# Ten looked-up tables instead of eight: four gathered sets per tile, lookups spread over the first two tiles, and layers 1 and 2 moved back to one PSUM bank each

A Trainium2 kernel in raw Bass, reviewed for correctness before it was run.

## The reference

~~~python
import numpy as np
import jax
import jax.numpy as jnp
def _softmax(x, axis=-1):
    return jax.nn.softmax(x, axis=axis)
def _gelu(x):
    return jax.nn.gelu(x, approximate=True)
def _silu(x):
    return jax.nn.silu(x)
def _sigmoid(x):
    return jax.nn.sigmoid(x)
def _layernorm(x, axis=-1, eps=1e-05):
    m = jnp.mean(x, axis=axis, keepdims=True)
    v = jnp.var(x, axis=axis, keepdims=True)
    return (x - m) / jnp.sqrt(v + eps)
def _scatter_add(tgt, idx, src, axis=0):
    return tgt.at[idx].add(src)
def _segment_sum(src, seg, n):
    return jax.ops.segment_sum(src, seg, n)
kernel_name = 'mk_dlrm_tower_d1_rec_r8_5f7763'
def setup_inputs(seed: int=0):
    np.random.seed(seed)
    _w = jnp.asarray
    def _rec_inputs():
        import jax
        import jax.numpy as jnp
        _tk = jax.random.key(seed)
        ids = jnp.stack([jax.random.randint(jax.random.fold_in(_tk, 200 + f), (512,), 0, v, jnp.int32) for f, v in enumerate([125000, 12500, 1000, 12500, 1000, 12500, 12500, 12500, 1000, 1000, 12500, 12500, 12500, 12500, 1000, 1000, 1250, 1250, 1250, 1000, 1000, 1250, 1000, 1000, 1000, 1000])], axis=1)
        tbl_0 = 0.05 * jax.random.normal(jax.random.fold_in(_tk, 500 + 0), (125000, 128), jnp.float32)
        tbl_1 = 0.05 * jax.random.normal(jax.random.fold_in(_tk, 500 + 1), (12500, 128), jnp.float32)
        tbl_2 = 0.05 * jax.random.normal(jax.random.fold_in(_tk, 500 + 2), (1000, 128), jnp.float32)
        tbl_3 = 0.05 * jax.random.normal(jax.random.fold_in(_tk, 500 + 3), (12500, 128), jnp.float32)
        tbl_4 = 0.05 * jax.random.normal(jax.random.fold_in(_tk, 500 + 4), (1000, 128), jnp.float32)
        tbl_5 = 0.05 * jax.random.normal(jax.random.fold_in(_tk, 500 + 5), (12500, 128), jnp.float32)
        tbl_6 = 0.05 * jax.random.normal(jax.random.fold_in(_tk, 500 + 6), (12500, 128), jnp.float32)
        tbl_7 = 0.05 * jax.random.normal(jax.random.fold_in(_tk, 500 + 7), (12500, 128), jnp.float32)
        tbl_8 = 0.05 * jax.random.normal(jax.random.fold_in(_tk, 500 + 8), (1000, 128), jnp.float32)
        tbl_9 = 0.05 * jax.random.normal(jax.random.fold_in(_tk, 500 + 9), (1000, 128), jnp.float32)
        tbl_10 = 0.05 * jax.random.normal(jax.random.fold_in(_tk, 500 + 10), (12500, 128), jnp.float32)
        tbl_11 = 0.05 * jax.random.normal(jax.random.fold_in(_tk, 500 + 11), (12500, 128), jnp.float32)
        tbl_12 = 0.05 * jax.random.normal(jax.random.fold_in(_tk, 500 + 12), (12500, 128), jnp.float32)
        tbl_13 = 0.05 * jax.random.normal(jax.random.fold_in(_tk, 500 + 13), (12500, 128), jnp.float32)
        tbl_14 = 0.05 * jax.random.normal(jax.random.fold_in(_tk, 500 + 14), (1000, 128), jnp.float32)
        tbl_15 = 0.05 * jax.random.normal(jax.random.fold_in(_tk, 500 + 15), (1000, 128), jnp.float32)
        tbl_16 = 0.05 * jax.random.normal(jax.random.fold_in(_tk, 500 + 16), (1250, 128), jnp.float32)
        tbl_17 = 0.05 * jax.random.normal(jax.random.fold_in(_tk, 500 + 17), (1250, 128), jnp.float32)
        tbl_18 = 0.05 * jax.random.normal(jax.random.fold_in(_tk, 500 + 18), (1250, 128), jnp.float32)
        tbl_19 = 0.05 * jax.random.normal(jax.random.fold_in(_tk, 500 + 19), (1000, 128), jnp.float32)
        tbl_20 = 0.05 * jax.random.normal(jax.random.fold_in(_tk, 500 + 20), (1000, 128), jnp.float32)
        tbl_21 = 0.05 * jax.random.normal(jax.random.fold_in(_tk, 500 + 21), (1250, 128), jnp.float32)
        tbl_22 = 0.05 * jax.random.normal(jax.random.fold_in(_tk, 500 + 22), (1000, 128), jnp.float32)
        tbl_23 = 0.05 * jax.random.normal(jax.random.fold_in(_tk, 500 + 23), (1000, 128), jnp.float32)
        tbl_24 = 0.05 * jax.random.normal(jax.random.fold_in(_tk, 500 + 24), (1000, 128), jnp.float32)
        tbl_25 = 0.05 * jax.random.normal(jax.random.fold_in(_tk, 500 + 25), (1000, 128), jnp.float32)
        _rk = jax.random.fold_in(_tk, 7)
        r_dense = -0.000520686 + 1.00062 * jax.random.normal(jax.random.fold_in(_rk, 101), (512, 128), jnp.float32)
        W_top1 = 0.0456912 * jax.random.normal(jax.random.fold_in(_tk, 801), (479, 512), jnp.float32)
        W_top2 = 0.0441942 * jax.random.normal(jax.random.fold_in(_tk, 802), (512, 256), jnp.float32)
        W_top3 = 0.0625 * jax.random.normal(jax.random.fold_in(_tk, 803), (256, 1), jnp.float32)
        b_top1 = jnp.zeros((512,), jnp.float32)
        b_top2 = jnp.zeros((256,), jnp.float32)
        return (r_dense, ids, tbl_0, tbl_1, tbl_2, tbl_3, tbl_4, tbl_5, tbl_6, tbl_7, tbl_8, tbl_9, tbl_10, tbl_11, tbl_12, tbl_13, tbl_14, tbl_15, tbl_16, tbl_17, tbl_18, tbl_19, tbl_20, tbl_21, tbl_22, tbl_23, tbl_24, tbl_25, W_top1, b_top1, W_top2, b_top2, W_top3)
    r_dense, ids, tbl_0, tbl_1, tbl_2, tbl_3, tbl_4, tbl_5, tbl_6, tbl_7, tbl_8, tbl_9, tbl_10, tbl_11, tbl_12, tbl_13, tbl_14, tbl_15, tbl_16, tbl_17, tbl_18, tbl_19, tbl_20, tbl_21, tbl_22, tbl_23, tbl_24, tbl_25, W_top1, b_top1, W_top2, b_top2, W_top3 = _rec_inputs()
    def _L0_rec_setup():
        import jax, jax.numpy as jnp
        import numpy as np
        B, NUM_EMBS, D = (2048, 26, 128)
        key = jax.random.key(seed)
        k1, k2 = jax.random.split(key)
        dense = jax.random.normal(k1, (B, D), dtype=jnp.float32)
        embs = jax.random.normal(k2, (B, NUM_EMBS, D), dtype=jnp.float32)
        return {'dense': dense, 'embs': embs}
    _L0_rec_all = _L0_rec_setup()
    _L0_rec_in = {k: v for k, v in _L0_rec_all.items() if k in ()}
    del _L0_rec_all
    return {'r_dense': r_dense, 'ids': ids, 'tbl_0': tbl_0, 'tbl_1': tbl_1, 'tbl_2': tbl_2, 'tbl_3': tbl_3, 'tbl_4': tbl_4, 'tbl_5': tbl_5, 'tbl_6': tbl_6, 'tbl_7': tbl_7, 'tbl_8': tbl_8, 'tbl_9': tbl_9, 'tbl_10': tbl_10, 'tbl_11': tbl_11, 'tbl_12': tbl_12, 'tbl_13': tbl_13, 'tbl_14': tbl_14, 'tbl_15': tbl_15, 'tbl_16': tbl_16, 'tbl_17': tbl_17, 'tbl_18': tbl_18, 'tbl_19': tbl_19, 'tbl_20': tbl_20, 'tbl_21': tbl_21, 'tbl_22': tbl_22, 'tbl_23': tbl_23, 'tbl_24': tbl_24, 'tbl_25': tbl_25, 'W_top1': W_top1, 'b_top1': b_top1, 'W_top2': W_top2, 'b_top2': b_top2, 'W_top3': W_top3}
def reference(r_dense, ids, tbl_0, tbl_1, tbl_2, tbl_3, tbl_4, tbl_5, tbl_6, tbl_7, tbl_8, tbl_9, tbl_10, tbl_11, tbl_12, tbl_13, tbl_14, tbl_15, tbl_16, tbl_17, tbl_18, tbl_19, tbl_20, tbl_21, tbl_22, tbl_23, tbl_24, tbl_25, W_top1, b_top1, W_top2, b_top2, W_top3):
    import jax
    import jax.numpy as jnp
    def _L0_rec_ref(dense, embs):
        import jax, jax.numpy as jnp
        import numpy as np
        B, NUM_EMBS, D = (2048, 26, 128)
        T = jnp.concatenate([dense[:, None, :], embs], axis=1)
        N = T.shape[1]
        Z = jnp.einsum('bnd,bmd->bnm', T, T)
        iu0, iu1 = jnp.triu_indices(N, k=1)
        return Z[:, iu0, iu1]
    e = jnp.stack([tbl_0[ids[:, 0]], tbl_1[ids[:, 1]], tbl_2[ids[:, 2]], tbl_3[ids[:, 3]], tbl_4[ids[:, 4]], tbl_5[ids[:, 5]], tbl_6[ids[:, 6]], tbl_7[ids[:, 7]], tbl_8[ids[:, 8]], tbl_9[ids[:, 9]], tbl_10[ids[:, 10]], tbl_11[ids[:, 11]], tbl_12[ids[:, 12]], tbl_13[ids[:, 13]], tbl_14[ids[:, 14]], tbl_15[ids[:, 15]], tbl_16[ids[:, 16]], tbl_17[ids[:, 17]], tbl_18[ids[:, 18]], tbl_19[ids[:, 19]], tbl_20[ids[:, 20]], tbl_21[ids[:, 21]], tbl_22[ids[:, 22]], tbl_23[ids[:, 23]], tbl_24[ids[:, 24]], tbl_25[ids[:, 25]]], axis=1)
    z = _L0_rec_ref(r_dense, e)
    z = z.reshape(z.shape[0], -1)
    h = jnp.concatenate([z, r_dense], axis=1)
    h = jnp.maximum(h @ W_top1 + b_top1, 0.0)
    h = jnp.maximum(h @ W_top2 + b_top2, 0.0)
    y = h @ W_top3
    return y
_drawn_inputs = setup_inputs
def setup_inputs(seed=0):
    import zlib
    import numpy as np
    out = dict(_drawn_inputs(seed))
    spreads = {'b_top1': (0.0, 0.1), 'b_top2': (0.0, 0.1)}
    factors = {}
    for name, (base, spread) in spreads.items():
        noise = np.random.default_rng([zlib.crc32(name.encode()), seed]).standard_normal(out[name].shape)
        drawn = base * np.exp(spread * noise) if base else spread * noise
        out[name] = jnp.asarray(drawn.astype(out[name].dtype))
    for name, factor in factors.items():
        out[name] = (out[name] * factor).astype(out[name].dtype)
    return out
~~~

## The kernel before

This version passed the check below.

~~~python
import concourse.bass as bass
from concourse import mybir
from contextlib import ExitStack
BATCH = 512
TABLES = 26
DIM = 128
VECTORS = TABLES + 1
HIDDEN1, HIDDEN2 = 512, 256
PAIRS = VECTORS * (VECTORS - 1) // 2
TILE = 128
TILES = BATCH // TILE
QUADS = 4
QUAD = 32
GROUPS = TILE // QUADS
HALF = GROUPS // 2
HALF_CYCLE = (VECTORS - 1) // 2
FOLDED = HALF_CYCLE + 1
SLABS = -(-FOLDED // QUADS)
K1 = SLABS + 1
CHUNKS1, CHUNKS2 = HIDDEN1 // 128, HIDDEN2 // 128
ROWS = [125000, 12500, 1000, 12500, 1000, 12500, 12500, 12500, 1000, 1000, 12500, 12500, 12500, 12500,
        1000, 1000, 1250, 1250, 1250, 1000, 1000, 1250, 1000, 1000, 1000, 1000]
EARLY, LATE = 3, 5
LOOKUPS = EARLY + LATE
LOOKED_UP = [f for f in range(TABLES) if ROWS[f] == min(ROWS)][:LOOKUPS]
GATHERED = [f for f in range(TABLES) if f not in LOOKED_UP]
NG = len(GATHERED)
LOAD_AHEAD = 3
CHUNKS = 8
TABLE_PARTS = min(ROWS) // CHUNKS
ORDER = [0] + [f + 1 for f in LOOKED_UP + GATHERED]
KEPT = 1 + LOOKUPS
GROUP = 4
SETS = [list(range(a, min(a + GROUP, NG))) for a in range(0, NG, GROUP)]
LATE_SETS = [list(range(a, min(a + GROUP, LATE))) for a in range(0, LATE, GROUP)]
ACT_SETS, DVE_SETS = (len(SETS) + 1) // 2, len(SETS) // 2
ID_CUT = GROUP * (len(SETS) // 2)
ID_PARTS = [(0, ID_CUT), (ID_CUT, NG)]
OPENING = [("look", 0), ("look", 1), ("turn", 0), ("look", 2), ("turn", 1), ("look", 3), ("turn", 2), ("turn", 3),
           ("look", 4), ("turn", 4), ("turn", 5), ("look", 5), ("turn", 6), ("gram", 0)] + \
          [("look", i) for i in range(6, LOOKUPS)]
assert sorted(i for step, i in OPENING if step == "look") == list(range(LOOKUPS))
assert sorted(i for step, i in OPENING if step == "turn") == list(range(len(SETS) + len(LATE_SETS)))
def first_sample(i):
    return 0 if i < EARLY else TILE
assert len(SETS) == 5, "the steps of a tile are laid out for five sets"
def slab_columns(s):
    return (FOLDED - s + QUADS - 1) // QUADS
def build(nc, dense, ids, lookup_ids, late_ids, row_ids, tables, w1, w2, b2, w3, keep_low, y):
    fp32, fp32r, i32 = mybir.dt.float32, mybir.dt.float32r, mybir.dt.int32
    ALU = mybir.AluOpType
    ACT = mybir.ActivationFunctionType
    with ExitStack() as ctx:
        def sb(name, shape, dt=fp32):
            return ctx.enter_context(nc.sbuf_tensor(name, shape, dt))
        def ps(name, shape):
            return ctx.enter_context(nc.psum_tensor(name, shape, fp32))
        def sem(name):
            return ctx.enter_context(nc.semaphore(name))
        identity = sb("identity", [128, 128])
        id_part = [sb(f"id_part{h}", [TILE, b - a], i32) for h, (a, b) in enumerate(ID_PARTS)]
        dense_rows = sb("dense_rows", [TILE, TILES, DIM])
        row_ids_sb = sb("row_ids_sb", [TABLE_PARTS, CHUNKS])
        table_sb = [sb(f"table_sb{i}", [TABLE_PARTS, CHUNKS, DIM]) for i in range(LOOKUPS)]
        ids_sb = [sb(f"ids_sb{i}", [TABLE_PARTS, BATCH], i32) for i in range(LOOKUPS)]
        high = [sb(f"high{i}", [TABLE_PARTS, CHUNKS, DIM], fp32r) for i in range(2)]
        low = [sb(f"low{i}", [TABLE_PARTS, CHUNKS, DIM], fp32r) for i in range(2)]
        onehot = [sb(f"onehot{i}", [TABLE_PARTS, CHUNKS, BATCH], fp32r) for i in range(2)]
        late_id_sb = sb("late_id_sb", [TILE, LATE], i32)
        late_rows = sb("late_rows", [TILE, LATE, DIM])
        rows = sb("rows", [TILE, NG, DIM])
        kept = sb("kept", [DIM, KEPT, BATCH])
        vectors = sb("vectors", [DIM, TILE, VECTORS])
        folded = sb("folded", [128, FOLDED, GROUPS])
        pairs = sb("pairs", [128, SLABS, TILE])
        keep_low_sb = sb("keep_low_sb", [128, FOLDED - 1], i32)
        w1_sb = sb("w1_sb", [128, K1, HIDDEN1])
        w2_sb = sb("w2_sb", [128, CHUNKS1, HIDDEN2])
        b2_sb = sb("b2_sb", [128, CHUNKS2])
        w3_sb = sb("w3_sb", [128, CHUNKS2])
        h1 = sb("h1", [128, CHUNKS1, TILE])
        h2 = sb("h2", [128, CHUNKS2, TILE])
        y_sb = sb("y_sb", [1, BATCH])
        turned = [ps(f"turned{i}", [DIM, GROUP, TILE]) for i in range(2)]
        gram = ps("gram", [128, 2, HALF, 32])
        kept_ps = [ps(f"kept_ps{i}", [DIM, BATCH]) for i in range(2)]
        h1_ps = ps("h1_ps", [128, 4, TILE])
        h2_ps = ps("h2_ps", [128, 4, TILE])
        layer1_ps = [h1_ps[:, c, :] for c in range(CHUNKS1 - 1)] + [kept_ps[0][:, 0:TILE]]
        layer2_ps = [h2_ps[:, c, :] for c in range(CHUNKS2 - 1)] + [kept_ps[1][:, 0:TILE]]
        layer1_last_ps = [h1_ps[:, 0, :], turned[0][:, 0, :], turned[1][:, 0, :], kept_ps[0][:, 0:TILE]]
        y_ps = h2_ps[0:1, CHUNKS2, :]
        s_ids = [sem(f"s_ids{h}") for h in range(2)]
        s_dense = sem("s_dense")
        s_mask = sem("s_mask")
        s_w1 = sem("s_w1")
        s_w2 = sem("s_w2")
        s_b2 = sem("s_b2")
        s_w3 = sem("s_w3")
        s_out = sem("s_out")
        s_gathered = [sem(f"s_gathered{k}") for k in range(len(SETS))]
        s_identity = sem("s_identity")
        s_pairs_init = sem("s_pairs_init")
        s_gram_zero = sem("s_gram_zero")
        s_row_ids = sem("s_row_ids")
        s_late_ids = sem("s_late_ids")
        s_late_gathered = [sem(f"s_late_gathered{j}") for j in range(len(LATE_SETS))]
        s_late_turned = sem("s_late_turned")
        s_late_act = sem("s_late_act")
        s_late_dve = sem("s_late_dve")
        s_table = [sem(f"s_table{i}") for i in range(LOOKUPS)]
        s_lookup_ids = [sem(f"s_lookup_ids{i}") for i in range(LOOKUPS)]
        s_high = sem("s_high")
        s_low = sem("s_low")
        s_onehot = sem("s_onehot")
        s_kept_ps = sem("s_kept_ps")
        s_kept = sem("s_kept")
        s_turned = sem("s_turned")
        s_vec_act = sem("s_vec_act")
        s_vec_dve = sem("s_vec_dve")
        s_vec_kept = sem("s_vec_kept")
        s_gram = sem("s_gram")
        s_far = sem("s_far")
        s_folded = sem("s_folded")
        s_pairs_act = sem("s_pairs_act")
        s_pairs_dve = sem("s_pairs_dve")
        s_h1_ps = sem("s_h1_ps")
        s_h1_last_ps = sem("s_h1_last_ps")
        s_h1 = sem("s_h1")
        s_h2_ps = sem("s_h2_ps")
        s_h2 = sem("s_h2")
        s_y_ps = sem("s_y_ps")
        s_y = sem("s_y")
        block = ctx.enter_context(nc.Block())
        @block.sync
        def _(sp):
            def load_ids_of_tile0(h):
                a, b = ID_PARTS[h]
                sp.dma_start(id_part[h][:], ids[0, :, a:b]).then_inc(s_ids[h], 16)
            def load_table(i):
                a = first_sample(i)
                sp.dma_start(table_sb[i][:], tables[LOOKED_UP[i]].rearrange("(p c) d -> p c d", c=CHUNKS))\
                  .then_inc(s_table[i], 16)
                sp.dma_start(ids_sb[i][:, a:], lookup_ids[i:i + 1, a:].partition_broadcast(TABLE_PARTS)
                             .rearrange("p o b -> p (o b)")).then_inc(s_lookup_ids[i], 16)
            load_ids_of_tile0(0)
            load_table(0)
            sp.dma_start(row_ids_sb[:], row_ids).then_inc(s_row_ids, 16)
            load_ids_of_tile0(1)
            sp.dma_start(late_id_sb[:], late_ids).then_inc(s_late_ids, 16)
            for i in range(1, LOOKUPS):
                if LOAD_AHEAD <= i < LOAD_AHEAD + 3:
                    sp.wait_ge(s_low, i - LOAD_AHEAD + 1)
                load_table(i)
            sp.dma_start(keep_low_sb[:], keep_low).then_inc(s_mask, 16)
            with sp.Fori(1, TILES) as t:
                for h, (a, b) in enumerate(ID_PARTS):
                    sp.wait_ge(s_ids[h], 16)
                    for k, members in enumerate(SETS):
                        if a <= members[0] < b:
                            sp.wait_ge(s_gathered[k], t * (16 * len(members)))
                    sp.dma_start(id_part[h][:], ids[bass.ds(t, 1), :, a:b].rearrange("o p f -> (o p) f"))\
                      .then_inc(s_ids[h], 16)
            sp.wait_ge(s_y, TILES)
            sp.dma_start(y.rearrange("b o -> o b"), y_sb[:]).then_inc(s_out, 16)
            sp.wait_ge(s_out, 16)
        @block.gpsimd
        def _(pool):
            pool.memset(identity[:], 0.0).then_inc(s_identity, 1)
            pool.wait_ge(s_identity, 1)
            pool.affine_select(out=identity[:], in_=identity[:], compare_op=ALU.not_equal, fill=1.0, base=0,
                               pattern=[[-1, 128]], channel_multiplier=1).then_inc(s_identity, 1)
            pool.memset(pairs[:], 0.0).then_inc(s_pairs_init, 1)
            pool.wait_ge(s_pairs_init, 1)
            pool.affine_select(out=pairs[:, 0, :], in_=pairs[:, 0, :], compare_op=ALU.not_equal, fill=1.0,
                               base=-VECTORS, pattern=[[0, TILE]], channel_multiplier=1).then_inc(s_pairs_init, 1)
            def gather_tile(t, first):
                for h, (a, b) in enumerate(ID_PARTS):
                    pool.wait_ge(s_ids[h], t * 16 + 16)
                    for k, members in enumerate(SETS):
                        if not a <= members[0] < b:
                            continue
                        if not first:
                            turned_before = pool.snap(t * len(SETS) + (k + 1 - len(SETS)))
                            pool.wait_ge(s_pairs_init, 2)
                            pool.wait_ge(s_turned, turned_before)
                        for g in members:
                            pool.indirect_dma_start(rows[:, g, :], None, tables[GATHERED[g]],
                                                    bass.IndirectOffsetOnAxis(id_part[h][:, g - a:g - a + 1], 0))\
                                .then_inc(s_gathered[k], 16)
            gather_tile(0, first=True)
            pool.wait_ge(s_late_ids, 16)
            for j, members in enumerate(LATE_SETS):
                for g in members:
                    pool.indirect_dma_start(late_rows[:, g, :], None, tables[LOOKED_UP[EARLY + g]],
                                            bass.IndirectOffsetOnAxis(late_id_sb[:, g:g + 1], 0))\
                        .then_inc(s_late_gathered[j], 16)
            with pool.Fori(1, TILES) as t:
                gather_tile(t, first=False)
        @block.tensor
        def _(pe):
            def turn_set(t, k, first):
                members = SETS[k]
                pe.wait_ge(s_gathered[k], t * (16 * len(members)) + 16 * len(members))
                evacuated, per_tile = (s_vec_dve, DVE_SETS) if k % 2 else (s_vec_act, ACT_SETS)
                if not first or k >= 2:
                    pe.wait_ge(evacuated, t * per_tile + k // 2)
                for i, g in enumerate(members):
                    last = pe.transpose(turned[k % 2][:, i, :], rows[:, g, :], identity[:])
                last.then_inc(s_turned, 1)
            def turn_late(j):
                pe.wait_ge(s_late_gathered[j], 16 * len(LATE_SETS[j]))
                n = len(SETS) + j
                pe.wait_ge(s_vec_dve if n % 2 else s_vec_act, DVE_SETS if n % 2 else ACT_SETS)
                if j >= 2:
                    pe.wait_ge(s_late_dve if n % 2 else s_late_act, j // 2)
                for i, g in enumerate(LATE_SETS[j]):
                    last = pe.transpose(turned[n % 2][:, i, :], late_rows[:, g, :], identity[:])
                last.then_inc(s_late_turned, 1)
            def pairs_ready(t, h):
                pe.wait_ge(s_pairs_act, 2 * t + (h + 1))
                pe.wait_ge(s_pairs_dve, 2 * t + (h + 1))
            def layer1(t):
                pairs_ready(t, 1)
                for c in range(CHUNKS1):
                    for k in range(SLABS):
                        pe.matmul(layer1_ps[c], w1_sb[:, k, c * 128:c * 128 + 128], pairs[:, k, :],
                                  start=(k == 0), stop=False)
                    last = pe.matmul(layer1_ps[c], w1_sb[:, SLABS, c * 128:c * 128 + 128],
                                     kept[:, 0, bass.ds(t * TILE, TILE)], start=False, stop=True)
                    if c >= CHUNKS1 - 2:
                        last.then_inc(s_h1_ps, 1)
            def layer1_last(t):
                outs = [layer1_last_ps[c] for c in range(CHUNKS1)]
                pe.wait_ge(s_vec_act, TILES * ACT_SETS)
                pe.wait_ge(s_vec_dve, TILES * DVE_SETS)
                for c in range(CHUNKS1):
                    pe.matmul(outs[c], w1_sb[:, SLABS, c * 128:c * 128 + 128],
                              kept[:, 0, t * TILE:t * TILE + TILE], start=True, stop=False)
                pairs_ready(t, 1)
                for c in range(CHUNKS1):
                    for k in range(SLABS):
                        last = pe.matmul(outs[c], w1_sb[:, k, c * 128:c * 128 + 128], pairs[:, k, :],
                                         start=False, stop=(k == SLABS - 1))
                    last.then_inc(s_h1_last_ps, 1)
            def layer2(t, last_tile=False):
                if not last_tile:
                    pe.wait_ge(s_h1, 2 * t + 1)
                for c in range(CHUNKS2):
                    for k in range(CHUNKS1):
                        if last_tile and c == 0:
                            pe.wait_ge(s_h1, 2 * t + (k + 1))
                        elif c == 0 and k == CHUNKS1 - 1:
                            pe.wait_ge(s_h1, 2 * t + 2)
                        last = pe.matmul(layer2_ps[c], w2_sb[:, k, c * 128:c * 128 + 128], h1[:, k, :],
                                         start=(k == 0), stop=(k == CHUNKS1 - 1))
                    last.then_inc(s_h2_ps, 1)
            def layer3(t):
                for k in range(CHUNKS2):
                    pe.wait_ge(s_h2, CHUNKS2 * t + (k + 1))
                    last = pe.matmul(y_ps, w3_sb[:, k:k + 1], h2[:, k, :], start=(k == 0), stop=(k == CHUNKS2 - 1))
                last.then_inc(s_y_ps, 1)
            def gram_tile(t, first):
                pe.wait_ge(s_vec_act, t * ACT_SETS + ACT_SETS)
                pe.wait_ge(s_vec_dve, t * DVE_SETS + DVE_SETS)
                pe.wait_ge(s_vec_kept, t + 1)
                if first:
                    pe.wait_ge(s_late_act, sum((len(SETS) + j) % 2 == 0 for j in range(len(LATE_SETS))))
                    pe.wait_ge(s_late_dve, sum((len(SETS) + j) % 2 == 1 for j in range(len(LATE_SETS))))
                for g in range(GROUPS):
                    if not first and g % HALF == 0:
                        pe.wait_ge(s_folded, 2 * t + (g // HALF - 1))
                    for q in range(QUADS):
                        v = vectors[:, q * GROUPS + g, :]
                        last = pe.matmul(gram[q * QUAD:q * QUAD + VECTORS, g // HALF, g % HALF, 0:VECTORS], v, v,
                                         start=True, stop=True)
                    if g % HALF == HALF - 1:
                        last.then_inc(s_gram, 1)
            pe.wait_ge(s_identity, 2)
            pe.wait_ge(s_dense, 16)
            for j in range(TILES):
                last = pe.transpose(kept_ps[0][:, j * TILE:j * TILE + TILE], dense_rows[:, j, :], identity[:])
            last.then_inc(s_kept_ps, 1)
            def look_up(i):
                pe.wait_ge(s_high, i + 1)
                pe.wait_ge(s_low, i + 1)
                if i >= 1:
                    pe.wait_ge(s_kept, i)
                a = first_sample(i)
                out = kept_ps[(i + 1) % 2][:, a:]
                for c in range(CHUNKS):
                    pe.wait_ge(s_onehot, CHUNKS * i + c + 1)
                    pe.matmul(out, high[i % 2][:, c, :], onehot[i % 2][:, c, a:], start=(c == 0), stop=False)
                    last = pe.matmul(out, low[i % 2][:, c, :], onehot[i % 2][:, c, a:],
                                     start=False, stop=(c == CHUNKS - 1))
                last.then_inc(s_kept_ps, 1)
            for step, i in OPENING:
                if step == "look":
                    look_up(i)
                elif step == "turn" and i < len(SETS):
                    turn_set(0, i, first=True)
                elif step == "turn":
                    turn_late(i - len(SETS))
                else:
                    pe.wait_ge(s_gram_zero, 1)
                    gram_tile(0, first=True)
            pe.wait_ge(s_kept, KEPT)
            pe.wait_ge(s_w1, 16)
            pe.wait_ge(s_w2, 16)
            pe.wait_ge(s_w3, 16)
            with pe.Fori(1, TILES) as t:
                turn_set(t, 0, first=False)
                turn_set(t, 1, first=False)
                layer1(t - 1)
                turn_set(t, 2, first=False)
                layer2(t - 1)
                turn_set(t, 3, first=False)
                layer3(t - 1)
                turn_set(t, 4, first=False)
                gram_tile(t, first=False)
            layer1_last(TILES - 1)
            layer2(TILES - 1, last_tile=True)
            layer3(TILES - 1)
        def set_columns(k):
            a = KEPT + SETS[k][0]
            return vectors[:, :, a:a + len(SETS[k])].rearrange("p b v -> p v b")
        def late_columns(j):
            a = 1 + EARLY + LATE_SETS[j][0]
            return vectors[:, :, a:a + len(LATE_SETS[j])].rearrange("p b v -> p v b")
        def move(copy, s, q, h):
            n, a = slab_columns(s), h * HALF
            return copy(pairs[s * QUAD:s * QUAD + VECTORS, 0:n, q * GROUPS + a:q * GROUPS + a + HALF],
                        folded[q * QUAD:q * QUAD + VECTORS, s:FOLDED:QUADS, a:a + HALF])
        ACT_MOVES = [(s, q) for s in range(QUADS) for q in (0, 1)]
        DVE_MOVES = [(s, q) for s in range(QUADS) for q in (2, 3)]
        @block.scalar
        def _(act):
            act.dma_start(dense_rows[:], dense.rearrange("(j p) d -> p j d", p=TILE)).then_inc(s_dense, 16)
            def take_set(t, k):
                act.wait_ge(s_turned, t * len(SETS) + k + 1)
                act.copy(set_columns(k), turned[0][:, 0:len(SETS[k]), :]).then_inc(s_vec_act, 1)
            def take_kept(t, first):
                if not first:
                    act.wait_ge(s_gram, 2 * t)
                n = 1 + EARLY if first else KEPT
                act.copy(vectors[:, :, 0:n].rearrange("p b v -> p v b"),
                         kept[:, 0:n, bass.ds(t * TILE, TILE)]).then_inc(s_vec_kept, 1)
            def move_pairs(t, first):
                if not first:
                    act.wait_ge(s_h1_ps, 2 * t)
                for h in range(2):
                    act.wait_ge(s_folded, 2 * t + (h + 1))
                    for s, q in ACT_MOVES:
                        last = move(act.copy, s, q, h)
                    last.then_inc(s_pairs_act, 1)
            def relu1(t):
                last = CHUNKS1 - 1
                act.wait_ge(s_h1_ps, 2 * t + 1)
                act.activation(h1[:, 0:last, :], h1_ps[:, 0:last, :], ACT.Relu).then_inc(s_h1, 1)
                act.wait_ge(s_h1_ps, 2 * t + 2)
                act.activation(h1[:, last, :], layer1_ps[last], ACT.Relu).then_inc(s_h1, 1)
            def relu2(t):
                for c in range(CHUNKS2):
                    act.wait_ge(s_h2_ps, CHUNKS2 * t + (c + 1))
                    act.activation(h2[:, c, :], layer2_ps[c], ACT.Relu, bias=b2_sb[:, c:c + 1]).then_inc(s_h2, 1)
            def split_high(i):
                act.wait_ge(s_table[i], 16)
                if i >= 2:
                    act.wait_ge(s_kept_ps, i)
                act.copy(high[i % 2][:], table_sb[i][:]).then_inc(s_high, 1)
            def keep(v):
                act.wait_ge(s_kept_ps, v + 1)
                a = first_sample(v - 1)
                act.copy(kept[:, v, a:], kept_ps[v % 2][:, a:]).then_inc(s_kept, 1)
            split_high(0)
            split_high(1)
            keep(0)
            for step, i in OPENING:
                if step == "look":
                    keep(i + 1)
                    if i + 2 < LOOKUPS:
                        split_high(i + 2)
                    if i == EARLY - 1:
                        act.wait_ge(s_kept, 1 + EARLY)
                        take_kept(0, first=True)
                elif step == "turn" and i % 2 == 0:
                    if i < len(SETS):
                        take_set(0, i)
                    else:
                        j = i - len(SETS)
                        act.wait_ge(s_late_turned, j + 1)
                        act.copy(late_columns(j), turned[0][:, 0:len(LATE_SETS[j]), :]).then_inc(s_late_act, 1)
                elif step == "gram":
                    act.dma_start(w1_sb[:], w1).then_inc(s_w1, 16)
                    act.dma_start(w2_sb[:], w2.rearrange("(k p) n -> p k n", p=128)).then_inc(s_w2, 16)
                    act.dma_start(b2_sb[:], b2).then_inc(s_b2, 16)
                    act.dma_start(w3_sb[:], w3).then_inc(s_w3, 16)
                    act.wait_ge(s_pairs_init, 2)
                    move_pairs(0, first=True)
            act.wait_ge(s_kept, KEPT)
            act.wait_ge(s_b2, 16)
            with act.Fori(1, TILES) as t:
                take_kept(t, first=False)
                take_set(t, 0)
                relu1(t - 1)
                take_set(t, 2)
                relu2(t - 1)
                take_set(t, 4)
                move_pairs(t, first=False)
            for c in range(CHUNKS1):
                act.wait_ge(s_h1_last_ps, c + 1)
                act.activation(h1[:, c, :], layer1_last_ps[c], ACT.Relu).then_inc(s_h1, 1)
            relu2(TILES - 1)
        @block.vector
        def _(dve):
            dve.memset(gram[:], 0.0).then_inc(s_gram_zero, 1)
            def take_set(t, k):
                dve.wait_ge(s_turned, t * len(SETS) + k + 1)
                dve.tensor_copy(set_columns(k), turned[1][:, 0:len(SETS[k]), :]).then_inc(s_vec_dve, 1)
            def fold(t, h, first):
                dve.wait_ge(s_gram, 2 * t + (h + 1))
                if not first:
                    dve.wait_ge(s_pairs_act, 2 * t)
                half = folded[:, :, h * HALF:h * HALF + HALF]
                columns = gram[:, h].rearrange("p g c -> p c g")
                dve.tensor_copy(half, columns[:, HALF_CYCLE:VECTORS]).then_inc(s_far, 1)
                dve.wait_ge(s_mask, 16)
                dve.wait_ge(s_far, 2 * t + (h + 1))
                dve.copy_predicated(half[:, 0:HALF_CYCLE],
                                    keep_low_sb[:].unsqueeze(2).to_broadcast([128, HALF_CYCLE, HALF]),
                                    columns[:, 0:HALF_CYCLE]).then_inc(s_folded, 1)
            def move_pairs(t, h, first):
                dve.wait_ge(s_folded, 2 * t + (h + 1))
                if not first:
                    dve.wait_ge(s_h1_ps, 2 * t)
                for s, q in DVE_MOVES:
                    last = move(dve.tensor_copy, s, q, h)
                last.then_inc(s_pairs_dve, 1)
            def take_y(t):
                dve.wait_ge(s_y_ps, t + 1)
                dve.tensor_copy(y_sb[:, bass.ds(t * TILE, TILE)], y_ps).then_inc(s_y, 1)
            def split_low(i):
                dve.wait_ge(s_high, i + 1)
                if i >= 2:
                    dve.wait_ge(s_kept_ps, i)
                dve.tensor_tensor(low[i % 2][:], table_sb[i][:], high[i % 2][:].bitcast(fp32), ALU.subtract)\
                   .then_inc(s_low, 1)
            def one_hot(i):
                dve.wait_ge(s_lookup_ids[i], 16)
                a = first_sample(i)
                for c in range(CHUNKS):
                    dve.tensor_scalar(onehot[i % 2][:, c, a:], ids_sb[i][:, a:], row_ids_sb[:, c:c + 1], None,
                                      ALU.is_equal).then_inc(s_onehot, 1)
            dve.wait_ge(s_row_ids, 16)
            for step, i in OPENING:
                if step == "look":
                    split_low(i)
                    one_hot(i)
                elif step == "turn" and i % 2 == 1:
                    if i < len(SETS):
                        take_set(0, i)
                    else:
                        j = i - len(SETS)
                        dve.wait_ge(s_late_turned, j + 1)
                        dve.tensor_copy(late_columns(j), turned[1][:, 0:len(LATE_SETS[j]), :])\
                           .then_inc(s_late_dve, 1)
                elif step == "gram":
                    dve.wait_ge(s_pairs_init, 2)
                    for h in range(2):
                        fold(0, h, first=True)
                        move_pairs(0, h, first=True)
            with dve.Fori(1, TILES) as t:
                take_set(t, 1)
                take_set(t, 3)
                take_y(t - 1)
                for h in range(2):
                    fold(t, h, first=False)
                    move_pairs(t, h, first=False)
            take_y(TILES - 1)
def kernel(**inputs):
    import numpy as np
    import concourse.bacc as bacc
    from concourse.bass_utils import run_bass_kernel_spmd
    w_top1 = np.asarray(inputs["W_top1"])
    w1 = np.zeros((128, K1, HIDDEN1), w_top1.dtype)
    keep_low = np.zeros((128, HALF_CYCLE), np.int32)
    for c in range(FOLDED):
        s, k = c % QUADS, c // QUADS
        for n in range(VECTORS):
            for m in (c, c + HALF_CYCLE):
                if c == HALF_CYCLE and m == c:
                    continue
                if 1 <= (m - n) % VECTORS <= HALF_CYCLE:
                    a, b = sorted((ORDER[n], ORDER[m]))
                    w1[s * QUAD + n, k] = w_top1[a * VECTORS - a * (a + 1) // 2 + b - a - 1]
                    if m == c:
                        for q in range(QUADS):
                            keep_low[q * QUAD + n, c] = 1
    w1[VECTORS, 0] = np.asarray(inputs["b_top1"])
    w1[:, SLABS] = w_top1[PAIRS:]
    arrays = {
        "dense": np.asarray(inputs["r_dense"]),
        "ids": np.ascontiguousarray(np.asarray(inputs["ids"])[:, GATHERED].reshape(TILES, TILE, NG)),
        "lookup_ids": np.ascontiguousarray(np.asarray(inputs["ids"])[:, LOOKED_UP].T),
        "late_ids": np.ascontiguousarray(np.asarray(inputs["ids"])[:TILE, LOOKED_UP[EARLY:]]),
        "row_ids": np.arange(TABLE_PARTS * CHUNKS, dtype=np.float32).reshape(TABLE_PARTS, CHUNKS),
        "w1": w1,
        "w2": np.asarray(inputs["W_top2"]),
        "b2": np.ascontiguousarray(np.asarray(inputs["b_top2"]).reshape(CHUNKS2, 128).T),
        "w3": np.ascontiguousarray(np.asarray(inputs["W_top3"]).reshape(CHUNKS2, 128).T),
        "keep_low": keep_low,
    }
    for f in range(TABLES):
        arrays[f"table{f}"] = np.asarray(inputs[f"tbl_{f}"])
    nc = bacc.Bacc("TRN2", target_bir_lowering=False, num_devices=1)
    ins = {n: nc.dram_tensor(n, a.shape, mybir.dt.from_np(a.dtype), kind="ExternalInput").ap()
           for n, a in arrays.items()}
    y = nc.dram_tensor("y", (BATCH, 1), mybir.dt.float32, kind="ExternalOutput").ap()
    build(nc, ins["dense"], ins["ids"], ins["lookup_ids"], ins["late_ids"], ins["row_ids"], [ins[f"table{f}"] for f in range(TABLES)],
          ins["w1"], ins["w2"], ins["b2"], ins["w3"], ins["keep_low"], y)
    return run_bass_kernel_spmd(nc, [arrays], core_ids=[0]).results[0]["y"]
~~~

## The change

Two more small tables are served by one-hot matmuls, so each tile after tile 0 gathers 16 tables in four even sets and transposes fewer rows. The seven late lookups fill samples 128 onwards, and tile 0 fetches those tables by row gathers. The remaining lookups are interleaved with tile 1's transposes and tile 0's dense layers, so tile 1 is unrolled and the loop runs from tile 2. Because the lookups now hold both `kept_ps` banks during tile 1, layers 1 and 2 write all their chunks to `h1_ps` and `h2_ps`, with one increment per layer; only the last tile keeps its split over several banks.

~~~diff
--- before.py
+++ after.py
@@ -19,9 +19,9 @@
 K1 = SLABS + 1
 CHUNKS1, CHUNKS2 = HIDDEN1 // 128, HIDDEN2 // 128
 ROWS = [125000, 12500, 1000, 12500, 1000, 12500, 12500, 12500, 1000, 1000, 12500, 12500, 12500, 12500,
         1000, 1000, 1250, 1250, 1250, 1000, 1000, 1250, 1000, 1000, 1000, 1000]
-EARLY, LATE = 3, 5
+EARLY, LATE = 3, 7
 LOOKUPS = EARLY + LATE
 LOOKED_UP = [f for f in range(TABLES) if ROWS[f] == min(ROWS)][:LOOKUPS]
 GATHERED = [f for f in range(TABLES) if f not in LOOKED_UP]
 NG = len(GATHERED)
@@ -35,16 +35,20 @@
 LATE_SETS = [list(range(a, min(a + GROUP, LATE))) for a in range(0, LATE, GROUP)]
 ACT_SETS, DVE_SETS = (len(SETS) + 1) // 2, len(SETS) // 2
 ID_CUT = GROUP * (len(SETS) // 2)
 ID_PARTS = [(0, ID_CUT), (ID_CUT, NG)]
-OPENING = [("look", 0), ("look", 1), ("turn", 0), ("look", 2), ("turn", 1), ("look", 3), ("turn", 2), ("turn", 3),
-           ("look", 4), ("turn", 4), ("turn", 5), ("look", 5), ("turn", 6), ("gram", 0)] + \
-          [("look", i) for i in range(6, LOOKUPS)]
-assert sorted(i for step, i in OPENING if step == "look") == list(range(LOOKUPS))
-assert sorted(i for step, i in OPENING if step == "turn") == list(range(len(SETS) + len(LATE_SETS)))
+TILE_STEPS = [("turn", 0), ("turn", 1), ("layer1", 0), ("turn", 2), ("layer2", 0), ("turn", 3), ("layer3", 0),
+              ("gram", 0)]
+FIRST_STEPS = [("look", 0), ("look", 1), ("turn", 0), ("look", 2), ("turn", 1), ("look", 3), ("turn", 2),
+               ("turn", 3), ("late", 0), ("look", 4), ("late", 1), ("gram", 0)]
+SECOND_STEPS = [("look", 5), ("turn", 0), ("turn", 1), ("look", 6), ("layer1", 0), ("turn", 2), ("look", 7),
+                ("layer2", 0), ("turn", 3), ("layer3", 0), ("look", 8), ("look", 9), ("gram", 0)]
+assert [i for step, i in FIRST_STEPS + SECOND_STEPS if step == "look"] == list(range(LOOKUPS))
+assert [i for step, i in FIRST_STEPS if step == "late"] == list(range(len(LATE_SETS)))
+for steps in (TILE_STEPS, FIRST_STEPS, SECOND_STEPS):
+    assert [i for step, i in steps if step == "turn"] == list(range(len(SETS)))
 def first_sample(i):
     return 0 if i < EARLY else TILE
-assert len(SETS) == 5, "the steps of a tile are laid out for five sets"
 def slab_columns(s):
     return (FOLDED - s + QUADS - 1) // QUADS
 def build(nc, dense, ids, lookup_ids, late_ids, row_ids, tables, w1, w2, b2, w3, keep_low, y):
     fp32, fp32r, i32 = mybir.dt.float32, mybir.dt.float32r, mybir.dt.int32
@@ -85,11 +89,10 @@
         gram = ps("gram", [128, 2, HALF, 32])
         kept_ps = [ps(f"kept_ps{i}", [DIM, BATCH]) for i in range(2)]
         h1_ps = ps("h1_ps", [128, 4, TILE])
         h2_ps = ps("h2_ps", [128, 4, TILE])
-        layer1_ps = [h1_ps[:, c, :] for c in range(CHUNKS1 - 1)] + [kept_ps[0][:, 0:TILE]]
-        layer2_ps = [h2_ps[:, c, :] for c in range(CHUNKS2 - 1)] + [kept_ps[1][:, 0:TILE]]
         layer1_last_ps = [h1_ps[:, 0, :], turned[0][:, 0, :], turned[1][:, 0, :], kept_ps[0][:, 0:TILE]]
+        layer2_last_ps = [h2_ps[:, 0, :], kept_ps[1][:, 0:TILE]]
         y_ps = h2_ps[0:1, CHUNKS2, :]
         s_ids = [sem(f"s_ids{h}") for h in range(2)]
         s_dense = sem("s_dense")
         s_mask = sem("s_mask")
@@ -125,8 +128,9 @@
         s_pairs_act = sem("s_pairs_act")
         s_pairs_dve = sem("s_pairs_dve")
         s_h1_ps = sem("s_h1_ps")
         s_h1_last_ps = sem("s_h1_last_ps")
+        s_h2_last_ps = sem("s_h2_last_ps")
         s_h1 = sem("s_h1")
         s_h2_ps = sem("s_h2_ps")
         s_h2 = sem("s_h2")
         s_y_ps = sem("s_y_ps")
@@ -223,14 +227,13 @@
             def layer1(t):
                 pairs_ready(t, 1)
                 for c in range(CHUNKS1):
                     for k in range(SLABS):
-                        pe.matmul(layer1_ps[c], w1_sb[:, k, c * 128:c * 128 + 128], pairs[:, k, :],
+                        pe.matmul(h1_ps[:, c, :], w1_sb[:, k, c * 128:c * 128 + 128], pairs[:, k, :],
                                   start=(k == 0), stop=False)
-                    last = pe.matmul(layer1_ps[c], w1_sb[:, SLABS, c * 128:c * 128 + 128],
+                    last = pe.matmul(h1_ps[:, c, :], w1_sb[:, SLABS, c * 128:c * 128 + 128],
                                      kept[:, 0, bass.ds(t * TILE, TILE)], start=False, stop=True)
-                    if c >= CHUNKS1 - 2:
-                        last.then_inc(s_h1_ps, 1)
+                last.then_inc(s_h1_ps, 1)
             def layer1_last(t):
                 outs = [layer1_last_ps[c] for c in range(CHUNKS1)]
                 pe.wait_ge(s_vec_act, TILES * ACT_SETS)
                 pe.wait_ge(s_vec_dve, TILES * DVE_SETS)
@@ -242,23 +245,29 @@
                     for k in range(SLABS):
                         last = pe.matmul(outs[c], w1_sb[:, k, c * 128:c * 128 + 128], pairs[:, k, :],
                                          start=False, stop=(k == SLABS - 1))
                     last.then_inc(s_h1_last_ps, 1)
-            def layer2(t, last_tile=False):
-                if not last_tile:
-                    pe.wait_ge(s_h1, 2 * t + 1)
+            def layer2(t):
+                pe.wait_ge(s_h1, t + 1)
                 for c in range(CHUNKS2):
                     for k in range(CHUNKS1):
-                        if last_tile and c == 0:
-                            pe.wait_ge(s_h1, 2 * t + (k + 1))
-                        elif c == 0 and k == CHUNKS1 - 1:
-                            pe.wait_ge(s_h1, 2 * t + 2)
-                        last = pe.matmul(layer2_ps[c], w2_sb[:, k, c * 128:c * 128 + 128], h1[:, k, :],
+                        last = pe.matmul(h2_ps[:, c, :], w2_sb[:, k, c * 128:c * 128 + 128], h1[:, k, :],
                                          start=(k == 0), stop=(k == CHUNKS1 - 1))
-                    last.then_inc(s_h2_ps, 1)
-            def layer3(t):
+                last.then_inc(s_h2_ps, 1)
+            def layer2_last(t):
+                for c in range(CHUNKS2):
+                    for k in range(CHUNKS1):
+                        if c == 0:
+                            pe.wait_ge(s_h1, t + (k + 1))
+                        last = pe.matmul(layer2_last_ps[c], w2_sb[:, k, c * 128:c * 128 + 128], h1[:, k, :],
+                                         start=(k == 0), stop=(k == CHUNKS1 - 1))
+                    last.then_inc(s_h2_last_ps, 1)
+            def layer3(t, last_tile=False):
+                if not last_tile:
+                    pe.wait_ge(s_h2, t + 1)
                 for k in range(CHUNKS2):
-                    pe.wait_ge(s_h2, CHUNKS2 * t + (k + 1))
+                    if last_tile:
+                        pe.wait_ge(s_h2, t + (k + 1))
                     last = pe.matmul(y_ps, w3_sb[:, k:k + 1], h2[:, k, :], start=(k == 0), stop=(k == CHUNKS2 - 1))
                 last.then_inc(s_y_ps, 1)
             def gram_tile(t, first):
                 pe.wait_ge(s_vec_act, t * ACT_SETS + ACT_SETS)
@@ -293,35 +302,36 @@
                     pe.matmul(out, high[i % 2][:, c, :], onehot[i % 2][:, c, a:], start=(c == 0), stop=False)
                     last = pe.matmul(out, low[i % 2][:, c, :], onehot[i % 2][:, c, a:],
                                      start=False, stop=(c == CHUNKS - 1))
                 last.then_inc(s_kept_ps, 1)
-            for step, i in OPENING:
-                if step == "look":
-                    look_up(i)
-                elif step == "turn" and i < len(SETS):
-                    turn_set(0, i, first=True)
-                elif step == "turn":
-                    turn_late(i - len(SETS))
-                else:
-                    pe.wait_ge(s_gram_zero, 1)
-                    gram_tile(0, first=True)
-            pe.wait_ge(s_kept, KEPT)
+            def steps_of_tile(t, steps, first=False):
+                for step, i in steps:
+                    if step == "look":
+                        look_up(i)
+                    elif step == "turn":
+                        turn_set(t, i, first)
+                    elif step == "late":
+                        turn_late(i)
+                    elif step == "layer1":
+                        layer1(t - 1)
+                    elif step == "layer2":
+                        layer2(t - 1)
+                    elif step == "layer3":
+                        layer3(t - 1)
+                    elif step == "gram":
+                        gram_tile(t, first)
+            pe.wait_ge(s_gram_zero, 1)
+            steps_of_tile(0, FIRST_STEPS, first=True)
             pe.wait_ge(s_w1, 16)
             pe.wait_ge(s_w2, 16)
             pe.wait_ge(s_w3, 16)
-            with pe.Fori(1, TILES) as t:
-                turn_set(t, 0, first=False)
-                turn_set(t, 1, first=False)
-                layer1(t - 1)
-                turn_set(t, 2, first=False)
-                layer2(t - 1)
-                turn_set(t, 3, first=False)
-                layer3(t - 1)
-                turn_set(t, 4, first=False)
-                gram_tile(t, first=False)
+            steps_of_tile(1, SECOND_STEPS)
+            pe.wait_ge(s_kept, KEPT)
+            with pe.Fori(2, TILES) as t:
+                steps_of_tile(t, TILE_STEPS)
             layer1_last(TILES - 1)
-            layer2(TILES - 1, last_tile=True)
-            layer3(TILES - 1)
+            layer2_last(TILES - 1)
+            layer3(TILES - 1, last_tile=True)
         def set_columns(k):
             a = KEPT + SETS[k][0]
             return vectors[:, :, a:a + len(SETS[k])].rearrange("p b v -> p v b")
         def late_columns(j):
@@ -338,32 +348,27 @@
             act.dma_start(dense_rows[:], dense.rearrange("(j p) d -> p j d", p=TILE)).then_inc(s_dense, 16)
             def take_set(t, k):
                 act.wait_ge(s_turned, t * len(SETS) + k + 1)
                 act.copy(set_columns(k), turned[0][:, 0:len(SETS[k]), :]).then_inc(s_vec_act, 1)
-            def take_kept(t, first):
-                if not first:
-                    act.wait_ge(s_gram, 2 * t)
-                n = 1 + EARLY if first else KEPT
-                act.copy(vectors[:, :, 0:n].rearrange("p b v -> p v b"),
-                         kept[:, 0:n, bass.ds(t * TILE, TILE)]).then_inc(s_vec_kept, 1)
+            def take_kept(t, a, b):
+                return act.copy(vectors[:, :, a:b].rearrange("p b v -> p v b"),
+                                kept[:, a:b, bass.ds(t * TILE, TILE)])
             def move_pairs(t, first):
                 if not first:
-                    act.wait_ge(s_h1_ps, 2 * t)
+                    act.wait_ge(s_h1_ps, t)
                 for h in range(2):
                     act.wait_ge(s_folded, 2 * t + (h + 1))
                     for s, q in ACT_MOVES:
                         last = move(act.copy, s, q, h)
                     last.then_inc(s_pairs_act, 1)
             def relu1(t):
-                last = CHUNKS1 - 1
-                act.wait_ge(s_h1_ps, 2 * t + 1)
-                act.activation(h1[:, 0:last, :], h1_ps[:, 0:last, :], ACT.Relu).then_inc(s_h1, 1)
-                act.wait_ge(s_h1_ps, 2 * t + 2)
-                act.activation(h1[:, last, :], layer1_ps[last], ACT.Relu).then_inc(s_h1, 1)
+                act.wait_ge(s_h1_ps, t + 1)
+                act.activation(h1[:], h1_ps[:], ACT.Relu).then_inc(s_h1, 1)
             def relu2(t):
+                act.wait_ge(s_h2_ps, t + 1)
                 for c in range(CHUNKS2):
-                    act.wait_ge(s_h2_ps, CHUNKS2 * t + (c + 1))
-                    act.activation(h2[:, c, :], layer2_ps[c], ACT.Relu, bias=b2_sb[:, c:c + 1]).then_inc(s_h2, 1)
+                    last = act.activation(h2[:, c, :], h2_ps[:, c, :], ACT.Relu, bias=b2_sb[:, c:c + 1])
+                last.then_inc(s_h2, 1)
             def split_high(i):
                 act.wait_ge(s_table[i], 16)
                 if i >= 2:
                     act.wait_ge(s_kept_ps, i)
@@ -374,44 +379,54 @@
                 act.copy(kept[:, v, a:], kept_ps[v % 2][:, a:]).then_inc(s_kept, 1)
             split_high(0)
             split_high(1)
             keep(0)
-            for step, i in OPENING:
-                if step == "look":
-                    keep(i + 1)
-                    if i + 2 < LOOKUPS:
-                        split_high(i + 2)
-                    if i == EARLY - 1:
-                        act.wait_ge(s_kept, 1 + EARLY)
-                        take_kept(0, first=True)
-                elif step == "turn" and i % 2 == 0:
-                    if i < len(SETS):
-                        take_set(0, i)
-                    else:
-                        j = i - len(SETS)
-                        act.wait_ge(s_late_turned, j + 1)
-                        act.copy(late_columns(j), turned[0][:, 0:len(LATE_SETS[j]), :]).then_inc(s_late_act, 1)
-                elif step == "gram":
-                    act.dma_start(w1_sb[:], w1).then_inc(s_w1, 16)
-                    act.dma_start(w2_sb[:], w2.rearrange("(k p) n -> p k n", p=128)).then_inc(s_w2, 16)
-                    act.dma_start(b2_sb[:], b2).then_inc(s_b2, 16)
-                    act.dma_start(w3_sb[:], w3).then_inc(s_w3, 16)
-                    act.wait_ge(s_pairs_init, 2)
-                    move_pairs(0, first=True)
-            act.wait_ge(s_kept, KEPT)
+            def steps_of_tile(t, steps, first=False):
+                for step, i in steps:
+                    if step == "look":
+                        if i == LOOKUPS - 1:
+                            act.wait_ge(s_kept, KEPT - 1)
+                            act.wait_ge(s_gram, 2 * t)
+                            take_kept(t, 0, KEPT - 1)
+                        keep(i + 1)
+                        if i + 2 < LOOKUPS:
+                            split_high(i + 2)
+                        if i == EARLY - 1:
+                            act.wait_ge(s_kept, 1 + EARLY)
+                            take_kept(t, 0, 1 + EARLY).then_inc(s_vec_kept, 1)
+                        if i == LOOKUPS - 1:
+                            act.wait_ge(s_kept, KEPT)
+                            take_kept(t, KEPT - 1, KEPT).then_inc(s_vec_kept, 1)
+                    elif step == "turn" and i % 2 == 0:
+                        take_set(t, i)
+                    elif step == "late" and (len(SETS) + i) % 2 == 0:
+                        act.wait_ge(s_late_turned, i + 1)
+                        act.copy(late_columns(i), turned[0][:, 0:len(LATE_SETS[i]), :]).then_inc(s_late_act, 1)
+                    elif step == "layer1":
+                        relu1(t - 1)
+                    elif step == "layer2":
+                        relu2(t - 1)
+                    elif step == "gram":
+                        if first:
+                            act.dma_start(w1_sb[:], w1).then_inc(s_w1, 16)
+                            act.dma_start(w2_sb[:], w2.rearrange("(k p) n -> p k n", p=128)).then_inc(s_w2, 16)
+                            act.dma_start(b2_sb[:], b2).then_inc(s_b2, 16)
+                            act.dma_start(w3_sb[:], w3).then_inc(s_w3, 16)
+                        move_pairs(t, first)
+            act.wait_ge(s_pairs_init, 2)
+            steps_of_tile(0, FIRST_STEPS, first=True)
             act.wait_ge(s_b2, 16)
-            with act.Fori(1, TILES) as t:
-                take_kept(t, first=False)
-                take_set(t, 0)
-                relu1(t - 1)
-                take_set(t, 2)
-                relu2(t - 1)
-                take_set(t, 4)
-                move_pairs(t, first=False)
+            steps_of_tile(1, SECOND_STEPS)
+            with act.Fori(2, TILES) as t:
+                act.wait_ge(s_gram, 2 * t)
+                take_kept(t, 0, KEPT).then_inc(s_vec_kept, 1)
+                steps_of_tile(t, TILE_STEPS)
             for c in range(CHUNKS1):
                 act.wait_ge(s_h1_last_ps, c + 1)
                 act.activation(h1[:, c, :], layer1_last_ps[c], ACT.Relu).then_inc(s_h1, 1)
-            relu2(TILES - 1)
+            for c in range(CHUNKS2):
+                act.wait_ge(s_h2_last_ps, c + 1)
+                act.activation(h2[:, c, :], layer2_last_ps[c], ACT.Relu, bias=b2_sb[:, c:c + 1]).then_inc(s_h2, 1)
         @block.vector
         def _(dve):
             dve.memset(gram[:], 0.0).then_inc(s_gram_zero, 1)
             def take_set(t, k):
@@ -431,9 +446,9 @@
                                     columns[:, 0:HALF_CYCLE]).then_inc(s_folded, 1)
             def move_pairs(t, h, first):
                 dve.wait_ge(s_folded, 2 * t + (h + 1))
                 if not first:
-                    dve.wait_ge(s_h1_ps, 2 * t)
+                    dve.wait_ge(s_h1_ps, t)
                 for s, q in DVE_MOVES:
                     last = move(dve.tensor_copy, s, q, h)
                 last.then_inc(s_pairs_dve, 1)
             def take_y(t):
@@ -451,32 +466,30 @@
                 for c in range(CHUNKS):
                     dve.tensor_scalar(onehot[i % 2][:, c, a:], ids_sb[i][:, a:], row_ids_sb[:, c:c + 1], None,
                                       ALU.is_equal).then_inc(s_onehot, 1)
             dve.wait_ge(s_row_ids, 16)
-            for step, i in OPENING:
-                if step == "look":
-                    split_low(i)
-                    one_hot(i)
-                elif step == "turn" and i % 2 == 1:
-                    if i < len(SETS):
-                        take_set(0, i)
-                    else:
-                        j = i - len(SETS)
-                        dve.wait_ge(s_late_turned, j + 1)
-                        dve.tensor_copy(late_columns(j), turned[1][:, 0:len(LATE_SETS[j]), :])\
+            def steps_of_tile(t, steps, first=False):
+                for step, i in steps:
+                    if step == "look":
+                        split_low(i)
+                        one_hot(i)
+                    elif step == "turn" and i % 2 == 1:
+                        take_set(t, i)
+                    elif step == "late" and (len(SETS) + i) % 2 == 1:
+                        dve.wait_ge(s_late_turned, i + 1)
+                        dve.tensor_copy(late_columns(i), turned[1][:, 0:len(LATE_SETS[i]), :])\
                            .then_inc(s_late_dve, 1)
-                elif step == "gram":
-                    dve.wait_ge(s_pairs_init, 2)
-                    for h in range(2):
-                        fold(0, h, first=True)
-                        move_pairs(0, h, first=True)
-            with dve.Fori(1, TILES) as t:
-                take_set(t, 1)
-                take_set(t, 3)
-                take_y(t - 1)
-                for h in range(2):
-                    fold(t, h, first=False)
-                    move_pairs(t, h, first=False)
+                    elif step == "layer3":
+                        take_y(t - 1)
+                    elif step == "gram":
+                        for h in range(2):
+                            fold(t, h, first)
+                            move_pairs(t, h, first)
+            dve.wait_ge(s_pairs_init, 2)
+            steps_of_tile(0, FIRST_STEPS, first=True)
+            steps_of_tile(1, SECOND_STEPS)
+            with dve.Fori(2, TILES) as t:
+                steps_of_tile(t, TILE_STEPS)
             take_y(TILES - 1)
 def kernel(**inputs):
     import numpy as np
     import concourse.bacc as bacc
~~~

## The check

The check is the build for the chip, then a run in the instruction-level simulator with its race detector on. The run must end, and the outputs must be finite and agree with the reference within bounds. The ways it can end:

A. it passes
B. a data race: two accesses to the same memory (SBUF, PSUM or DRAM) that nothing orders, a PSUM bank conflict among them
C. a semaphore race: a wait that different increments can meet, or an increment or clear that is not ordered with a wait and can change what the wait sees
D. deadlock or hang: instructions wait on each other for ever, whether the build finds the cycle, the simulator stops, or the run times out
E. NaN or inf turns up in an output or on the way
F. wrong values: finite, but they differ from the reference by more than the check allows
G. a read of memory that was never written or still holds another tile's data, or an access out of bounds
H. the build refuses the kernel: no space, an operand or instruction that the hardware rules do not allow, or a check of the builder such as low-precision accumulation
I. the chip stops the program with an error

## The review, before the run

**Constants.** Twelve tables have 1000 rows and ten are looked up, so NG = 16, four sets, KEPT = 11 and ACT_SETS = DVE_SETS = 2. `ID_PARTS` is (0,8),(8,16), and set starts 0, 4 / 8, 12 fall cleanly. Late sets have 4 and 3 members and fill columns 4–7 and 8–10. Gathered sets fill 11–26. All 27 columns are covered, and `ORDER` follows on the host.

**Space.** SBUF comes to about 181 KiB per partition (tables 40, ids 20, one-hots 32, kept 22, vectors 13.5), under the roughly 208 KiB the Trainium skill's SBUF page gives. PSUM stays at 8 banks. About 65 semaphores are used.

**kept_ps.** Lookup i writes bank (i+1)%2, last read by `keep(i-1)`; `pe.wait_ge(s_kept, i)` covers it. `layer1` and `layer2` no longer touch these banks, so lookups 6 to 9 around them are safe. The last tile's use follows `pe.wait_ge(s_kept, KEPT)`.

**high/low/onehot.** Refill i waits `s_kept_ps >= i`, which `look_up(i-2)` raises. The same DVE wait precedes `one_hot(i)`.

**turned.** Late 0 uses bank 0 after `s_vec_act >= 2`; late 1 uses bank 1 after `s_vec_dve >= 2`. Tile 1's turn 0 only waits `s_vec_act >= 2`, which does not cover the late copies. `gram_tile(0)` already waited `s_late_act >= 1` and `s_late_dve >= 1` on the same engine, so both banks are free.

**vectors, the place deserving least trust.** In tile 1, ACT runs `take_set(1, 0)` before its explicit `s_gram` wait. It has passed `s_folded >= 2` in `move_pairs(0)`, and DVE raised that after `s_gram >= 2`. `s_turned >= 5` also comes from a transpose behind the Gram matmuls. `take_kept(1, 0, 10)` waits `s_kept >= 10` with exactly keeps 0–9 issued. Column 10 follows `s_kept >= 11` and carries the sole `s_vec_kept` increment, making 2, as `gram_tile(1)` needs.

**h1_ps.** Four groups share one bank, but each finishes before the next `start`, which clears bits and not data. ACT reads only after the single increment. PE rewrites the bank only after an earlier `layer2` waited `s_h1`.

**h2_ps.** `y_ps` shares this bank. `layer3` waits `s_h2 >= t+1`, raised after both Relus. The next `layer2` follows `pairs_ready`, whose `s_pairs_dve` comes after `take_y` in DVE order.

**Counts.**
- `s_h1_ps` reaches 3, and `move_pairs(t)` waits t.
- `s_h1` reaches 3, then `layer2_last(3)` waits 4 to 7.
- `s_h2` reaches 3, then the last `layer3` waits 4 and 5.
- `s_h2_last_ps` reaches 2, `s_y_ps` and `s_y` reach 4.
- `s_vec_act` and `s_vec_dve` reach 8, as `layer1_last` asks.

**Deadlock.** PE, ACT and DVE walk the same step lists.
- PE look 4 needs `split_low(4)`, behind `take_set(0,3)`; PE turns set 3 first.
- PE look 7 needs `split_high(7)`, issued in ACT's look 5.
- PE look 8 needs `split_low(8)`, behind `take_y(0)`; PE runs layer 3 first.
- The last high split, 9, is issued in ACT's look 7.
- The weight DMAs go out before `move_pairs(0)`, and PE waits for them only after `gram_tile(0)`.
- SP and Pool still loop from 1; gathers of tile 1 wait for `s_turned` values 1 to 4, all raised in tile 0.

**Uninitialised reads.** Late lookups fill only samples 128 onwards of `kept`. Tile 0 reads columns 0–3 only, and tile 1 starts at sample 128.

**Numerics.** The exact high/low split and the fp32 matmuls are unchanged.

**Remaining doubt.** `wait_ge(s_h1_ps, t)` now takes the bare loop value, but `bass.ds(t, 1)` and `t + 1` already worked.

Chances: A 87%, B 4%, C 1%, D 3%, E 0.5%, F 2%, G 1%, H 1%, I 0.5%.

Forecast: A

## The result

The version passed the check.

## Why

The version before the change passed the same check, so its repeated patterns start from a passing base. What remains is the changed ordering, bank use and counts.

**The lookup banks.** `look_up(i)` writes `kept_ps[(i + 1) % 2]`, last read by `keep(i - 1)`, and `pe.wait_ge(s_kept, i)` orders the two. In tile 1 the dense layers of tile 0 now sit between lookups. Had `layer1` kept its fourth chunk in `kept_ps[0]`, it would have followed lookup 6. By then PE has waited only for `s_kept >= 6`, which covers `keep(0)` to `keep(5)`. `keep(6)` reads `kept_ps[0]`, so its read and the matmul's write would have been unordered. Writing every chunk to `h1_ps[:, c, :]` removes this.

**One increment per layer.** With all four chunks in one bank, ACT may read only after the last matmul, and `last.then_inc(s_h1_ps, 1)` now stands outside the chunk loop. With the old early increment, ACT could have read `h1_ps` while PE wrote its last chunk there. `layer2` follows the same rule. `layer2_last` still increments per chunk and may, because its second chunk lies in `kept_ps[1]`.

**`h2_ps` and `y_ps` in one bank.** `layer3(t)` waits for `s_h2 >= t + 1`, raised by the second Relu. The next write to the bank comes after `pairs_ready`. Its `s_pairs_dve` value is raised by DVE moves that follow `take_y` in the step list.

**The split `take_kept` of tile 1.** Before `keep(10)`, ACT waits for `s_kept >= KEPT - 1`, which is 10, and ten keeps (0 to 9) have been issued. A wait for `KEPT` there would have stopped ACT on an increment of its own later instruction. Only the copy of column 10 increments `s_vec_kept`. An increment on the first part too would have let `gram_tile(1)` start before column 10 was written.

**Overwriting `vectors`.** `take_set(1, 0)` waits for `s_turned >= 5`, raised by a transpose that PE issues after the matmuls of `gram_tile(0)`. `take_kept` waits for `s_gram >= 2`. The late copies are ordered too, since `gram_tile(0)` waits for `s_late_act` and `s_late_dve`.

**Counts.** Three loop-style layers leave `s_h1` and `s_h2` at 3. `layer2_last(3)` then waits for 4 to 7 on `s_h1`, matched by four separate Relus. `layer3(3, last_tile=True)` waits for 4 and 5 on `s_h2`, matched by two. A formula left at `2 * t` would have asked for more than had been raised: `layer2(1)` would have waited for 3 on `s_h1` when only two increments could have been made.

**No cycle.** PE, ACT and DVE filter the same lists in the same order. The furthest reach is the split made two lookups ahead: `split_high(7)` comes in ACT's step for lookup 5, `split_high(9)` in its step for lookup 7. Lookup 8 on DVE stands behind `take_y(0)`, and PE runs `layer3(0)` before lookup 8.

The slips described here are read from the code and were not run. One passing run does not show which of the waits are strictly needed, nor the numerical margin left by two more tables in the one-hot path.

## On a chip

The pass leaves open how the chip multiplies the `fp32r` high and low halves, on which the looked-up rows depend; nothing shown settles it. By the Trainium skill's PSUM page the hardware does not arbitrate bank collisions, so bank safety on a chip rests on the same semaphore waits counted above.

## The review in hindsight

The forecast was right. The step that decided it was checking the banks against the new interleaving: the review noted that "`layer1` and `layer2` no longer touch these banks, so lookups 6 to 9 around them are safe". It then tied `h1_ps` to "the single increment".

It also chose its least trusted place well. ACT's write of `vectors` in `take_set(1, 0)` comes before its explicit `s_gram` wait, and the review found two other chains that order it. It checked "exactly keeps 0–9 issued" against the wait for 10, which rules out ACT blocking itself at that wait.

No real flaw shows. The remark that the split and matmuls are "unchanged" was not worked out for two more tables, but the operations are the same and the run agreed within bounds.

## What to carry to other kernels

When work is interleaved differently, list every PSUM bank that the moved steps share with their new neighbours, and find the wait that covers the last read of each. When outputs that lay in several banks are merged into one, move the completion increment to the last matmul, because the PSUM page of the Trainium skill counts another engine's read of the same bank and quadrant as a collision even at other columns. When increments per trip change, recount each wait formula to the last tile, and check that an engine never waits for an increment it issues later itself.
